# A change to a kernel

A Trainium2 kernel in raw Bass. Each change is traced through the code before it is run; then its result is given, and at the end why.

## The inputs

From the reference program:

~~~python
kernel_name = 'mk_perceiver_d2_seqx_r8_ce5e40'
~~~

The reference program's inputs, by name, type and shape:

~~~text
x: float32 [8, 64, 256]
ctx_2048: float32 [8, 128, 256]
L0_xattn_Wq: float32 [256, 256]
L0_xattn_bq: float32 [256]
L0_xattn_Wkv: float32 [256, 512]
L0_xattn_bkv: float32 [512]
L0_xattn_Wp: float32 [256, 256]
L0_xattn_bp: float32 [256]
L0_attn_Wq: float32 [256, 2048]
L0_attn_Wk: float32 [256, 2048]
L0_attn_Wv: float32 [256, 2048]
L0_attn_Wo: float32 [2048, 256]
L0_attn_lambda_init: float32 [16]
L0_ffn_w_gate: float32 [256, 8]
L0_ffn_w_gate_up: float32 [8, 256, 256]
L0_ffn_w_down: float32 [8, 128, 256]
L0_ffn_w_sh_gate_up: float32 [256, 1024]
L0_ffn_w_sh_down: float32 [512, 256]
L1_xattn_q_w: float32 [256, 2048]
L1_xattn_q_b: float32 [2048]
L1_xattn_k_w: float32 [256, 2048]
L1_xattn_k_b: float32 [2048]
L1_xattn_v_w: float32 [256, 2048]
L1_xattn_v_b: float32 [2048]
L1_xattn_ki_w: float32 [256, 2048]
L1_xattn_ki_b: float32 [2048]
L1_xattn_vi_w: float32 [256, 2048]
L1_xattn_vi_b: float32 [2048]
L1_xattn_o_w: float32 [2048, 256]
L1_xattn_o_b: float32 [256]
L1_xattn_nq_s: float32 [2048]
L1_xattn_nkt_s: float32 [2048]
L1_xattn_nki_s: float32 [2048]
L1_attn_W_latent: float32 [256, 128]
L1_attn_b_latent: float32 [128]
L1_attn_W_d: float32 [256, 2048]
L1_attn_b_d: float32 [2048]
L1_attn_W_proj: float32 [2048, 256]
L1_attn_b_proj: float32 [256]
L1_ffn_Wg: float32 [8, 256]
L1_ffn_w1: float32 [8, 704, 256]
L1_ffn_w3: float32 [8, 704, 256]
L1_ffn_w2: float32 [8, 256, 704]
~~~

## The kernel

This version passes the check below. Parts that the changes do not touch are left out, as marked.

~~~python
from contextlib import ExitStack
import numpy as np
import concourse.bass as bass
from concourse import mybir
ALU = mybir.AluOpType
ACT = mybir.ActivationFunctionType
AX = mybir.AxisListType
F32 = mybir.dt.float32
F32R = mybir.dt.float32r
BF16 = mybir.dt.bfloat16
I16 = mybir.dt.int16
P = 128
# ... lines 13 to 15 left out
NT = B * T // P
NTOK = B * T
S = 128
# ... lines 19 to 51 left out
def build(nc, x_in, ctx_in, w_x0, w_l0a, w_l0f, w_l1p, w_l1x, w_l1a, w_l1f, gates, vecs, rows, ident_in, mask_in, rope_in, rotm_in, wl_in, out):
    with ExitStack() as top:
# ... lines 54 to 57 left out
        ps = top.enter_context(nc.psum_tensor("ps", [P, 8, 512], F32))
# ... lines 59 to 68 left out
        ident_bf = sb("ident_bf", [P, P], BF16)
# ... lines 70 to 290 left out
        def busy(pe, bank, count):
            for _ in range(count):
                nc.tensor.matmul(ps[:, bank, :], ident_bf[:], ident_bf[:].unsqueeze(1).broadcast_to([P, 4, P]), start=True, stop=True)
# ... lines 294 to 305 left out
        def ln_act(act, n, base=0):
            for j in range(2):
                bank, hi, _ = ln_views(j, base)
                act.wait_ge(ln_t, 2 * n + j + 1)
                nc.scalar.activation(hi, bank, ACT.Copy).then_inc(ln_hi, 1)
        def twice_of(part, off):
            return part[:, off:off + D].unsqueeze(1).broadcast_to([1, 2, D])
        def twice(off):
            return row[:, off:off + D].unsqueeze(1).broadcast_to([1, 2, D])
        def y_start(off):
            src = twice(off) if off is not None else zero[:, :].broadcast_to([1, 512])
            for k in range(2):
                nc.tensor.matmul(ps[:, 6 + k, :], ones[0:1, :], src, start=True, stop=False, skip_group_check=True)
        def y_tile(t, o, w, first=False, final=False):
            last = mm3(ps[:, 6 + t // 2, (t % 2) * D:(t % 2 + 1) * D], o, w, first and t % 2 == 0, final and t % 2 == 1, skip_group_check=True)
# ... lines 321 to 455 left out
        def l0x_pe_before(pe):
# ... lines 457 to 462 left out
            def repeat(bank, count):
                for _ in range(count):
                    nc.tensor.matmul(ps[:, bank, 0:2 * P], vti[:, 0, 0:P], vti[:, 0, 0:2 * P], start=True, stop=True)
            def bias_rows(bank, off):
                for k in range(2):
                    nc.tensor.matmul(ps[:, bank + k, :], row_one, twice_of(row_hi, off), start=True, stop=False, skip_group_check=True)
                    nc.tensor.matmul(ps[:, bank + k, :], row_one, twice_of(row_lo, off), start=False, stop=False, skip_group_check=True)
            def keys(h, a, b, final):
                for t in range(4 * h, 4 * h + 4):
                    for c in range(C2):
                        last = nc.tensor.matmul(ps[:, K_BANK[h] + (t % 4) // 2, (t % 2) * D:(t % 2 + 1) * D], a[:, c, t * P:(t + 1) * P], b[:, c, D:2 * D], start=False,
                                                stop=final and t % 2 == 1 and c == 1, skip_group_check=True)
                return last
            pe.wait_ge(filled, 1)
            repeat(CT_BANK[0], 16)
            pe.wait_ge(row_lo_done, 1)
            bias_rows(K_BANK[0], R_BK)
            pe.wait_ge(ident_loaded, 16)
            context(0)
            context(1)
            for h in range(2):
                pe.wait_ge(ct_hi_done, h + 1)
                keys(h, ct_hi, wx_hi, False)
                pe.wait_ge(x0["wk_lo"], 1)
                keys(h, ct_hi, wx_lo, False)
                pe.wait_ge(ct_lo_done, h + 1)
                keys(h, ct_lo, wx_hi, True).then_inc(x0["mm"], 1)
                if h == 0:
                    bias_rows(K_BANK[1], R_BK)
            ln_pe(pe, 0, CT_BANK[0])
            bias_rows(Q_BANK, R_BQ)
            def values(c0):
                for j in range(2):
                    for c in range(C2):
                        cols = slice(2 * D + c0 * P, 2 * D + (c0 + 1) * P)
                        last = mm3(ps[:, V_BANK[c0] + j, :], (wx_hi[:, c, cols], wx_lo[:, c, cols]),
                                   (ct_hi[:, c, j * 512:(j + 1) * 512], ct_lo[:, c, j * 512:(j + 1) * 512]), c == 0, c == 1)
                last.then_inc(x0["mm"], 1)
            pe.wait_ge(ln_hi, 2)
            pe.wait_ge(wq_loaded, 16)
            for t in range(NT):
                for c in range(C2):
                    last = nc.tensor.matmul(ps[:, Q_BANK + t // 2, (t % 2) * D:(t % 2 + 1) * D], xt_full[:, c, t * P:(t + 1) * P], wx[:, c, 0:D], start=False,
                                            stop=t % 2 == 1 and c == 1, skip_group_check=True)
            last.then_inc(x0["mm"], 1)
            pe.wait_ge(wx_split, 1)
            for c in range(C2):
                pe.wait_ge(x0["ke"], c + 1)
                values(c)
            pe.wait_ge(x0["idbf"], 3)
            pe.wait_ge(x0["q2"], 1)
            repeat(Q_BANK, 12)
            pe.wait_ge(x0["qrep"], 3)
            for part in range(2):
                for n in ("k1", "k2", "krep"):
                    pe.wait_ge(x0[n], part + 1)
                l0x_turn(pe, 0, part)
            pe.wait_ge(x0["ve"], 1)
        VI_TURN = (3, 17)
        def l0x_turn_values(pe, c):
            pe.wait_ge(x0["vti"], 2 * (c + 1))
            pe.wait_ge(x0["qkt"], (3, 6)[c])
            for k in range(NKT):
                last = nc.tensor.transpose(bank_bf(1)[:, k * P:(k + 1) * P], vti[:, c, k * P:(k + 1) * P], ident_bf[:])
            last.then_inc(x0["vi_t"], 1)
        PART = 8
        def turn_bank(pair, part):
            return bank_bf(0 if pair == 0 and part else 1)
        def l0x_turn(pe, pair, part):
            if pair and part:
                pe.wait_ge(x0["qkt"], 2 * pair + part)
            if pair == 1:
                pe.wait_ge(x0["qkt"], 2)
            if (pair, part) in ((1, 1), (3, 0)):
                pe.wait_ge(x0["vi"], pair // 2 + 1)
            cols = slice(pair * 2 * HW, (pair + 1) * 2 * HW)
            tiles = [q_rep[:, t, cols] for t in range(NT)] + [k_rep[:, t, cols] for t in range(NKT)]
            for k, tile in enumerate(tiles[PART * part:PART * (part + 1)]):
                last = nc.tensor.transpose(turn_bank(pair, part)[:, k * P:(k + 1) * P], tile, ident_bf[:])
            last.then_inc(x0["turn"], 1)
        ACT_CASTS = (61, 63)
        UNITS, CAST, VL, TURN, OUT = NT * H, 4, 7, (2, 4), 6
        def slot(m):
            return flat(ps[:, 2 + 2 * (m % 3):4 + 2 * (m % 3), :])
        def exists(i, n):
            return not isinstance(i, int) or n >= 0
        def l0x_pe_unit(pe, n):
            k, a, t, pair, u = n % 8, (n % 8) // 4, n % 4, n // 8, (n // 8) % 2
            if n < UNITS:
                if k == 0 and n:
                    pe.wait_ge(x0["qkt"], 2 * pair + 2)
                if n == 2:
                    pe.wait_ge(x0["ve"], 2)
                if n >= 3:
                    pe.wait_ge(x0["e"], n - 2)
                for j in range(2):
                    if n == 0:
                        pe.wait_ge(x0["qkt"], j + 1)
                    last = nc.tensor.matmul(slot(n)[:, j * 512:(j + 1) * 512], qkt[64 * a:64 * a + 48, u, t * P:(t + 1) * P],
                                            qkt[64 * a:64 * a + 48, u, NTOK + j * 512:NTOK + (j + 1) * 512], start=True, stop=True)
                last.then_inc(x0["s"], 1)
            if n >= VL:
                q, kp = divmod(n - VL, 8)
                if kp == 0 and q > 0:
                    pe.wait_ge(x0["out"], q)
                if kp == 0 and q % 4 == 0:
                    pe.wait_ge(x0["vi"], q // 4 + 1)
                if n - VL in ACT_CASTS:
                    pe.wait_ge(x0["pta"], ACT_CASTS.index(n - VL) + 1)
                else:
                    pe.wait_ge(x0["pt"], n - VL + 1 - sum(m < n - VL for m in ACT_CASTS))
                for kk in range(NKT):
                    last = nc.tensor.matmul(ps[:, 0, 256 + 16 * kp:272 + 16 * kp], pt[:, (n - VL) % RING, kk * P:(kk + 1) * P],
                                            vi[:, kk, q * 32 + (kp // 4) * HD0:q * 32 + (kp // 4) * HD0 + HD0], start=kk == 0, stop=kk == NKT - 1)
                last.then_inc(x0["pv"], 1)
            if k in TURN and pair + 1 < H // 2:
                l0x_turn(pe, pair + 1, TURN.index(k))
        def l0x_turn_out(pe, c):
            for t in range(NT):
                last = nc.tensor.transpose(ps[:, 1 + c, t * P:(t + 1) * P], xn[:, t, c * P:(c + 1) * P], ident[:])
            last.then_inc(x0["at_t"], 1)
        def l0x_out(pe, c, tiles):
            pe.wait_ge(x0["at_lo"], c + 1)
            for t in tiles:
                last = y_tile(t, xt(c, t * P, P), (wx_hi[:, c, 3 * D:], wx_lo[:, c, 3 * D:]), False, c == 1)
            if c == 1:
                last.then_inc(x0["y"], 1)
        def l0x_pe(pe):
            l0x_pe_before(pe)
            for n in range(UNITS + VL):
                l0x_pe_unit(pe, n)
                if n in VI_TURN:
                    l0x_turn_values(pe, VI_TURN.index(n))
                if n == UNITS:
                    pe.wait_ge(x0["qkt"], H)
                    pe.wait_ge(x0["out"], H // 4)
                    l0x_turn_out(pe, 0)
                if n == UNITS + 1:
                    pe.wait_ge(consts, CONSTS)
                    pe.wait_ge(x0["e"], UNITS - 1)
                    nc.tensor.matmul(ps[:, 4, 0:H], ones[0:1, :], row[:, R_LAM:R_LAM + H], start=True, stop=True).then_inc(l0["lam"], 1)
                    pe.wait_ge(row_lo_done, 2)
                    for k in range(2):
                        nc.tensor.matmul(ps[:, 6 + k, :], out_one, twice_of(out_hi, 0), start=True, stop=False, skip_group_check=True)
                        nc.tensor.matmul(ps[:, 6 + k, :], out_one, twice_of(out_lo, 0), start=False, stop=False, skip_group_check=True)
                if n == UNITS + 2:
                    l0x_out(pe, 0, half(0))
            l0x_out(pe, 0, half(1))
            pe.wait_ge(x0["out"], H // 2)
            l0x_turn_out(pe, 1)
            busy(pe, 5, 3)
            l0x_out(pe, 1, range(NT))
        def l0x_pool(pool):
            wx_low(pool, 2, 2)
        def wx_low(pool, k, n):
            pool.wait_ge(x0["wx_hi"], n)
            cols = slice(k * D, (k + 1) * D)
            nc.gpsimd.tensor_tensor(wx_lo[:, :, cols], wx[:, :, cols], wx_hi[:, :, cols].bitcast(F32), ALU.subtract).then_inc(wx_split, 1)
        def l0x_pool_units(pool):
            def unit(n):
                r = n % RING
                pool.wait_ge(turned_in[r], (n // RING + 1) * 16)
                if n >= RING:
                    pool.wait_ge(x0["pv"], n - RING + 1)
                nc.gpsimd.tensor_copy(pt[:, r, :], pti[:, r, :]).then_inc(x0["pt"], 1)
            def bias(n):
                col, b = 2 * (n // 8) + (n % 4) * H + n % 8 // 4, n % 3
                pool.wait_ge(x0["nm"], n + 1)
                if n >= 3:
                    pool.wait_ge(x0["e"], n - 2)
                nc.gpsimd.tensor_scalar(nb[:, b:b + 1], nm[:, b:b + 1], qs[:, col:col + 1], LN255, ALU.mult, ALU.add).then_inc(x0["nb"], 1)
            def value_ints(c, j):
                pool.wait_ge(x0["vq"], c + 1)
                nc.gpsimd.tensor_tensor(vti[:, c, j * 512:(j + 1) * 512], vf[:, c, j * 512:(j + 1) * 512], rnd[:, :].broadcast_to([P, 512]), ALU.subtract).then_inc(x0["vti"], 1)
            for n in range(UNITS + CAST):
                if n < UNITS:
                    bias(n)
                if n in (0, 1, 13, 14):
                    value_ints(n // 13, n % 13)
                if n == 2:
                    wx_low(pool, 3, 3)
                if n == 5:
                    pool.wait_ge(row_hi_done, 4)
                    nc.gpsimd.tensor_tensor(out_lo, row[:, R_BP:R_BP + D], out_hi.bitcast(F32), ALU.subtract).then_inc(row_lo_done, 1)
                if n >= CAST and n - CAST not in ACT_CASTS:
                    unit(n - CAST)
            lo_part(pool, "a", 0, L0A[0], L0A)
            value_lo(pool, 0)
        def l0x_sync(sp):
            for n in range(UNITS):
                r = n % RING
                sp.wait_ge(x0["e"], n + 1)
                if n >= RING:
                    sp.wait_ge(x0["pt"], n - RING + 1)
                sp.dma_start_transpose(pti[:, r, :].rearrange("p (k q) -> p k q", q=P), ei[:, r, :]).then_inc(turned_in[r], 16)
        def l0x_act(act):
            act.wait_ge(row_loaded, 16)
            act.wait_ge(set_up, 1)
# ... lines 661 to 707 left out
            def unit(n):
# ... lines 709 to 715 left out
                nc.scalar.activation(ei[:, n % RING, :], slot(n), ACT.Exp, bias=nb[:, n % 3:n % 3 + 1],
                                     scale=qs[:, col:col + 1], accum_out=sums[:, u, k:k + 1]).then_inc(x0["e"], 1)
            for n in range(UNITS):
# ... lines 719 to 731 left out
        def l0x_dve(dve):
# ... lines 733 to 737 left out
            nc.vector.tensor_copy(ident_bf[:], ident[:]).then_inc(x0["idbf"], 1)
# ... lines 739 to 765 left out
            def per_head(ap, j):
                return of_half(ap, j).unsqueeze(2).broadcast_to([P, 4 * H, HD0])
# ... lines 768 to 792 left out
            nc.vector.scalar_tensor_tensor(heads(qf, 0), in_bank(Q_BANK), 0.25, qr[:].unsqueeze(2).broadcast_to([P, NT * H, HD0]), ALU.mult, ALU.mult).then_inc(x0["q2"], 1)
# ... lines 794 to 811 left out
            def outputs(pair, u):
# ... lines 813 to 815 left out
                for a in range(2):
                    last = nc.vector.tensor_tensor(xn[:, :, bass.ds(32 * pair + HD0 * a, HD0)], ps[:, 0, 256 + 64 * a:320 + 64 * a].rearrange("p (t e) -> p t e", t=NT),
                                                   rs[:, 4 * a:4 * a + 4].unsqueeze(2).broadcast_to([P, NT, HD0]), ALU.mult)
                last.then_inc(x0["out"], 1)
            def unit(n):
                k, pair, u = n % 8, n // 8, (n // 8) % 2
                if n < UNITS:
# ... lines 823 to 825 left out
                    nc.vector.tensor_reduce(nm[:, n % 3:n % 3 + 1], slot(n), AX.X, ALU.max, negate=True).then_inc(x0["nm"], 1)
# ... lines 827 to 835 left out
            for n in range(UNITS + OUT + 1):
                if n == UNITS:
# ... lines 838 to 1013 left out
        def wide(ap, n, k):
            return ap.unsqueeze(2).broadcast_to([P, n, k])
        def l0a_dve(dve):
# ... lines 1017 to 1030 left out
            def head(h, u):
# ... lines 1032 to 1036 left out
                nc.vector.tensor_tensor(st.rearrange("p (f g k) -> p f g k", f=2, g=4), ps[:, 0:2, 0:256].rearrange("p f (g k) -> p f g k", g=4),
                                        mask[:].unsqueeze(1).unsqueeze(1).broadcast_to([P, 2, 4, T]), ALU.add).then_inc(l0["se"], 1)
# ... lines 1039 to 1118 left out
        def ffn_down(m, u, bank, r0, r1, first, final, closing=False):
            for t in range(NT):
                o = (h_hi[r0:r1, u, t * P:(t + 1) * P], h_lo[r0:r1, u, t * P:(t + 1) * P])
                last = mm3(ps[:, bank + t // 2, (t % 2) * D:(t % 2 + 1) * D], o, wb(u, 0, D, r0, r1),
                           first and t % 2 == 0, final and t % 2 == 1, skip_group_check=True)
# ... lines 1124 to 1414 left out
        def l1x_pool(pool):
# ... lines 1416 to 1421 left out
            def root(cols, n):
                pool.wait_ge(l1["var"], n)
                nc.gpsimd.tensor_tensor(rms[:, cols], rms[:, cols], neghalf[:, 0:1].broadcast_to([P, cols.stop - cols.start]), ALU.pow).then_inc(l1["var"], 1)
# ... lines 1425 to 1497 left out
        def l1x_dve(dve):
# ... lines 1499 to 1510 left out
            for m in range(H):
# ... lines 1512 to 1517 left out
                if m == MS_AT + 3:
                    dve.wait_ge(l1["var"], 2)
                    nc.vector.tensor_tensor(acc[:, 0:1024].rearrange("p (t n) -> p t n", n=P), ident[:].unsqueeze(1).broadcast_to([P, NKT, P]),
                                            rms[:, 0:NKT].unsqueeze(2).broadcast_to([P, NKT, P]), ALU.mult).then_inc(l1["diag"], 1)
# ... lines 1522 to 1586 left out
            nc.vector.tensor_tensor(rk, rk, rms[:, NKT:NKT + NT].unsqueeze(2).broadcast_to([P, NT, S]), ALU.mult).then_inc(l1["placed"], 1)
# ... lines 1588 to 1621 left out
        def l1a_scores(pe, j):
# ... lines 1623 to 1625 left out
            if j in MASK_PE:
                nc.tensor.matmul(ps[:, 3, :], ident_bf[:], mask_bf[:].unsqueeze(1).broadcast_to([P, B, T]), start=True, stop=False, skip_group_check=True)
            apart(pe)
            for b in range(B):
                cols = slice(b * T, (b + 1) * T)
                for e in range(2):
                    for a in range(2):
                        r = rows_of(a)
                        last = nc.tensor.matmul(ps[r, 3, cols], qrot[r, e, cols], krot[r, e, cols], start=e == 0 and j not in MASK_PE, stop=e == 1, skip_group_check=True)
# ... lines 1635 to 1714 left out
        def l1a_act(act):
# ... lines 1716 to 1718 left out
            def spread(k, n):
                return ps[:, 2, T * k:T * (k + n)].rearrange("p (a k) -> p a k", a=n).unsqueeze(2).broadcast_to([P, n, B, T])
            def table(k, n):
                return tab[:, k:k + n, :].rearrange("p a (b k) -> p a b k", k=T)
            for dst, src in ((wk_hi, wl_hi), (wk_lo, wl_lo)):
                for c in range(C2):
                    last = nc.scalar.activation(dst[:, c], src[:, c, :].rearrange("p (i e) -> p e i", e=2).unsqueeze(2).broadcast_to([P, 2, 2, T]).bitcast(F32), ACT.Copy)
# ... lines 1726 to 1767 left out
        def l1a_dve(dve):
            ln_dve(dve, 4)
            def by_table(dst, bank, bias, e):
                return nc.vector.scalar_tensor_tensor(dst[:], ps[:, bank, :].unsqueeze(1).broadcast_to([P, 2, NTOK]), bias, tab[:, 2 * e:2 * e + 2, :], ALU.add, ALU.mult)
# ... lines 1772 to 1790 left out
            def shifted(j):
                c = Count(count_of(j))
                dve.wait_ge(la["s"], j + 1)
                if j not in MASK_PE:
                    nc.vector.tensor_tensor(groups(st), groups(ps[:, 3, :]), mask[:].unsqueeze(1).broadcast_to([P, 8, T]), ALU.add).then_inc(la["dve"], 1)
# ... lines 1796 to 1887 left out
        def _(sp):
# ... lines 1889 to 1910 left out
        def _(pool):
# ... lines 1912 to 1921 left out
        def _(act):
# ... lines 1923 to 1929 left out
        def _(dve):
# ... lines 1931 to 1937 left out
        def _(pe):
# ... lines 1939 to 2002 left out
~~~

## The check

Each version is built for the chip and then run in the instruction-level simulator with its race detector on. The run must end, and the outputs must be finite and agree with the reference within bounds. A version can fail by a data race, a semaphore race, a deadlock, NaN or inf, wrong values, a read of memory that it has not written, or a refusal by the build. The simulator fills memory that was never written with NaN and refuses most reads of bytes that still belong to an earlier tile. The race detector takes semaphore waits and drains, with what follows from them, as order. Queue order serves between TensorE's matmuls and transposes, except in the row-tile case below; on another engine it does not order a compute instruction's write after an earlier compute instruction's read, whatever the distance. It also counts as data races, when nothing orders them, two engines on one PSUM bank and 32-partition quadrant, reads included; two matmuls from different row tiles of one tiling mode into one bank and quadrant; and two Pool instructions in which different Q7 cores both read or both write the same 16 partitions, the cores being counted from each operand's start partition. A wait on an engine's compute instruction covers its earlier compute instructions. Most reads of SBUF or PSUM bytes last written under another tensor's name are refused, padding included.

## Change 1, to the kernel above

~~~diff
--- before.py
+++ after.py
@@ -555,6 +555,8 @@
                     pe.wait_ge(x0["ve"], 2)
                 if n >= 3:
                     pe.wait_ge(x0["e"], n - 2)
+                if n >= 8:
+                    nc.tensor.matmul(slot(n)[:, 0:512], ident_bf[:], ident_bf[:].unsqueeze(1).broadcast_to([P, 4, P]), start=True, stop=True)
                 for j in range(2):
                     if n == 0:
                         pe.wait_ge(x0["qkt"], j + 1)
~~~

### Trace

1. The diff has one hunk, in `l0x_pe_unit`. For `n >= 8` (inside `if n < UNITS`) it adds one matmul before the two score matmuls. It writes `slot(n)[:, 0:512]`, the first bank of the slot, with `start=True, stop=True`. It reads `ident_bf` as stationary operand and `ident_bf` broadcast to [P, 4, P] as moving operand. No semaphore is waited on or incremented.

2. Operand legality. `ident_bf` is [P, P] BF16. The moving operand is 128 partitions by 4 x 128 = 512 elements; the output is 128 x 512 F32, one 2 KiB bank. `slot(m)` is `flat(ps[:, 2 + 2 * (m % 3):4 + 2 * (m % 3), :])`, two banks of 512, so columns 0:512 are exactly its first bank. `busy` issues the same operands into `ps[:, bank, :]`. The Trainium skill's PSUM page allows one bank per matmul output, which holds here.

3. Who writes `ident_bf` before the first read? `nc.vector.tensor_copy(ident_bf[:], ident[:]).then_inc(x0["idbf"], 1)` writes it on Vector; the PE executes `pe.wait_ge(x0["idbf"], 3)` in `l0x_pe_before`, ahead of any unit. The transposes in `l0x_turn` already read it from there. The read is closed.

4. Does the slot still have a reader when the new matmul starts? For n = 8: slot 8 % 3 = 2, banks 6 and 7; the earlier user is unit 5. The PE waits `x0["e"] >= n - 2 = 6`, placed just above the addition. Scalar's `activation(ei..., slot(n), ACT.Exp, ...)` increments `e` once per unit, so 6 covers units 0 to 5. Vector's `tensor_reduce(nm..., slot(n), ...)` of unit 5 increments `nm`; Pool's `bias(5)` waits `nm >= 6` and increments `nb`. Scalar's wait on `nb` is in left-out lines of `unit`, but the exponential uses `nb` as bias, and the original score matmuls need the same order at the same place.

5. Middle trip n = 33: slot 0, banks 2 and 3, wait `e >= 31`, covering units 0 to 30; unit 30 used slot 0. Last trip n = UNITS - 1. UNITS is `NT * H`; the four-tile indexing `t = n % 4` gives NT = 4, and `ACT_CASTS = (61, 63)` suggests UNITS = 64. There n = 63, slot 0, wait `e >= 61`, covering unit 60, also slot 0. The first bank is free each time.

6. Do other accesses share banks 2 to 7 in this stretch? PV results go to bank 0 columns 256 and up. `turn_bank` gives bank 0 or 1, and value turns use bank 1. `ps[:, 4, 0:H]` and the bias rows into banks 6 and 7 come at n == UNITS + 1, outside the guarded branch. Setup reads of banks such as Q_BANK precede n = 8 and are already followed by units 0 to 7 in all three slots. Nothing new overlaps.

7. Can the identity values survive into the scores? The next instructions for j = 0 write `slot(n)[:, 0:512]` with `start=True, stop=True`, all 128 rows (`t * P:(t + 1) * P` as stationary columns) and 512 columns. By the skill's PSUM page, a `first_mm` matmul clears the bits of the bank and overwrites. The whole dummy product is replaced, and readers are released only by `last.then_inc(x0["s"], 1)` on the j = 1 matmul.

8. Row tiles: is PE-to-PE order enough? The dummy contracts over 128 partitions. The scores use `qkt[64 * a:64 * a + 48, ...]`, 48 partitions starting at 0 or 64, so a = 0 for n = 8 to 11 and a = 1 for n = 12 to 15. The race concerns two matmuls of different row tiles of one tiling mode. A 128-row matmul uses the full array, while the 48-row one sits in a 64-row tile: the modes differ, and the full one covers either row group. Consecutive score units of differing `a` go to different slots, and reuse of one slot passes through the `e` wait. The surrounding stream already alternates full-array transposes and PV matmuls with score matmuls, though into other banks. For the same-bank pair, the check states queue order serves between TensorE instructions except across row tiles; the full array is not another row tile of the same mode.

9. Counts and accumulation. No increment is added, so `s`, `pv`, `turn` and `e` thresholds stay. The added matmul follows all waits of the branch except the j = 0 `qkt` wait at n == 0, which n >= 8 excludes. No accumulation group is open in banks 2 to 7: the score groups each open and close in one instruction, and the 6/7 bias rows begin later. No cycle arises.

10. Weighing. The riskiest access is the dummy write into the slot's first bank; `pe.wait_ge(x0["e"], n - 2)` protects the earlier reader and `start=True` on the j = 0 matmul replaces the data. The residual doubt is the detector's treatment of the full-array and 64-row pair. The forecast is a pass, with extra PE work only.

Verdict before the run: it passes the check (chance of passing: 92 in 100).

### Result

The version passed the check.

## Why change 1 passed

A near version failed with a data race:

~~~text
PsumBankConflict: PSUM bank conflict (core 0): DVE READ(ps) and the earlier PE WRITE(ps) both use PSUM bank 0, partitions 0-31, and nothing orders them: the earlier instruction is PE instruction #296 and engine DVE is only synchronized with PE instructions through #294.
Prior Instruction I-5565 :  PE Matmult out=[dt.float32@ps_set:[[4096, 128], [1, 256]]] in=[dt.bfloat16@ident_bf_set:[[128, 128], [0, 2], [1, 128]], dt.bfloat16@ident_bf_set:[[128, 128], [1, 128]]] start_tensor_calc=True stop_tensor_calc=True tile_size=(128, 128) tile_position=(0, 0) 
[cut]
~~~

From that version to this one:

~~~diff
--- before.py
+++ after.py
@@ -556,4 +556,6 @@
                 if n >= 3:
                     pe.wait_ge(x0["e"], n - 2)
+                if n >= 8:
+                    nc.tensor.matmul(slot(n)[:, 0:512], ident_bf[:], ident_bf[:].unsqueeze(1).broadcast_to([P, 4, P]), start=True, stop=True)
                 for j in range(2):
                     if n == 0:
@@ -576,7 +578,4 @@
                                             vi[:, kk, q * 32 + (kp // 4) * HD0:q * 32 + (kp // 4) * HD0 + HD0], start=kk == 0, stop=kk == NKT - 1)
                 last.then_inc(x0["pv"], 1)
-            if 8 <= n < UNITS:
-                for _ in range(2):
-                    nc.tensor.matmul(ps[:, 0, 0:256], ident_bf[:], ident_bf[:].unsqueeze(1).broadcast_to([P, 2, P]), start=True, stop=True, skip_group_check=True)
             if k in TURN and pair + 1 < H // 2:
                 l0x_turn(pe, pair + 1, TURN.index(k))
~~~

The easiest place to break is the reuse of a slot. For n = 8, `slot(n)` is banks 6 and 7, last used by unit 5. `pe.wait_ge(x0["e"], n - 2)` stands above the addition and waits for 6, so the exponentials of units 0 to 5 have finished. The identity product is then overwritten by the j = 0 score matmul, which covers the same 128 partitions and 512 columns with `start=True`. Readers are released by `then_inc(x0["s"], 1)` on the j = 1 matmul, which follows the addition on the PE queue.

The near version put its extra matmuls into `ps[:, 0, 0:256]` after `last.then_inc(x0["pv"], 1)`. The message shows this write: PE #296, 256 columns of `ident_bf`, while DVE is synchronized only through #294. The DVE reader is likely `outputs`, which reads `ps[:, 0, 256 + 64 * a:...]`: different columns, same bank. The rule comes from the message and from the PSUM page, which says to guard by bank and quadrant, not by address. Placing the extra work ahead of the releasing increment, in a bank already waited for, removes the conflict. The full-array and 64-row pair in one bank raised no complaint here; chip behaviour was not run.

The trace in hindsight. The forecast was right. Steps 4, 5 and 7 decided it: the `e` wait covers the slot's earlier user, and the score matmul replaces the product before `s` rises. One slip, without effect: step 9 names only the j = 0 `qkt` wait as following the addition, but at n == 0 the code waits on `qkt` for both j = 0 and j = 1; n >= 8 excludes both. Recounted: n = 8 waits for 6 and reuses unit 5's slot; n = 33 waits for 31 and reuses unit 30's; n = 63 waits for 61 and reuses unit 60's.

Step 4 rested on Scalar's left-out wait on `nb` for the Vector read. Step 3 rested on the left-out other increments of `idbf`. Step 5 inferred 64 units. The pass settles, for the checker, the doubt in step 8 about the full-array and 64-row matmuls in one bank.

To carry over. When filler matmuls are added, check which later increment covers them: one placed after the increment that releases a reader of the same PSUM bank and quadrant, with no wait or drain that orders the two, is unordered with that reader, even at other columns, while one placed after the slot's free-wait and before its release is covered.
